# Retrieval gather regrouped into turns of two laps over all five accumulator slots, with one turn count per tile in place of separate front and back lap counts

A Trainium2 kernel in raw Bass, reviewed for correctness before it was run.

## The reference

~~~python
import numpy as np
import jax
import jax.numpy as jnp
def _softmax(x, axis=-1):
    return jax.nn.softmax(x, axis=axis)
def _gelu(x):
    return jax.nn.gelu(x, approximate=True)
def _silu(x):
    return jax.nn.silu(x)
def _sigmoid(x):
    return jax.nn.sigmoid(x)
def _layernorm(x, axis=-1, eps=1e-05):
    m = jnp.mean(x, axis=axis, keepdims=True)
    v = jnp.var(x, axis=axis, keepdims=True)
    return (x - m) / jnp.sqrt(v + eps)
def _scatter_add(tgt, idx, src, axis=0):
    return tgt.at[idx].add(src)
def _segment_sum(src, seg, n):
    return jax.ops.segment_sum(src, seg, n)
kernel_name = 'mk_rec_standalone_d1_rec_r8_f955ca'
def setup_inputs(seed: int=0):
    np.random.seed(seed)
    _w = jnp.asarray
    def _rec_inputs():
        import jax
        import jax.numpy as jnp
        _rk = jax.random.key(seed)
        r_user_rep = -0.000928989 + 1.00043 * jax.random.normal(jax.random.fold_in(_rk, 1), (512, 512), jnp.float32)
        r_indices = jnp.stack([jax.random.randint(jax.random.fold_in(jax.random.fold_in(_rk, 2), 0), (512,), 55, 99965, jnp.int32), jax.random.randint(jax.random.fold_in(jax.random.fold_in(_rk, 2), 1), (512,), 48, 12496, jnp.int32), jax.random.randint(jax.random.fold_in(jax.random.fold_in(_rk, 2), 2), (512,), 45, 99915, jnp.int32), jax.random.randint(jax.random.fold_in(jax.random.fold_in(_rk, 2), 3), (512,), 60, 99946, jnp.int32), jax.random.randint(jax.random.fold_in(jax.random.fold_in(_rk, 2), 4), (512,), 7, 99948, jnp.int32), jax.random.randint(jax.random.fold_in(jax.random.fold_in(_rk, 2), 5), (512,), 33, 99999, jnp.int32), jax.random.randint(jax.random.fold_in(jax.random.fold_in(_rk, 2), 6), (512,), 75, 99987, jnp.int32), jax.random.randint(jax.random.fold_in(jax.random.fold_in(_rk, 2), 7), (512,), 20, 99950, jnp.int32), jax.random.randint(jax.random.fold_in(jax.random.fold_in(_rk, 2), 8), (512,), 14, 99970, jnp.int32), jax.random.randint(jax.random.fold_in(jax.random.fold_in(_rk, 2), 9), (512,), 36, 99989, jnp.int32), jax.random.randint(jax.random.fold_in(jax.random.fold_in(_rk, 2), 10), (512,), 4, 99993, jnp.int32), jax.random.randint(jax.random.fold_in(jax.random.fold_in(_rk, 2), 11), (512,), 56, 99973, jnp.int32), jax.random.randint(jax.random.fold_in(jax.random.fold_in(_rk, 2), 12), (512,), 15, 99974, jnp.int32), jax.random.randint(jax.random.fold_in(jax.random.fold_in(_rk, 2), 13), (512,), 97, 99986, jnp.int32), jax.random.randint(jax.random.fold_in(jax.random.fold_in(_rk, 2), 14), (512,), 23, 99998, jnp.int32), jax.random.randint(jax.random.fold_in(jax.random.fold_in(_rk, 2), 15), (512,), 57, 99994, jnp.int32), jax.random.randint(jax.random.fold_in(jax.random.fold_in(_rk, 2), 16), (512,), 6, 12495, jnp.int32), jax.random.randint(jax.random.fold_in(jax.random.fold_in(_rk, 2), 17), (512,), 1, 12469, jnp.int32), jax.random.randint(jax.random.fold_in(jax.random.fold_in(_rk, 2), 18), (512,), 24, 99879, jnp.int32), jax.random.randint(jax.random.fold_in(jax.random.fold_in(_rk, 2), 19), (512,), 200, 99973, jnp.int32), jax.random.randint(jax.random.fold_in(jax.random.fold_in(_rk, 2), 20), (512,), 89, 12495, jnp.int32), jax.random.randint(jax.random.fold_in(jax.random.fold_in(_rk, 2), 21), (512,), 68, 99881, jnp.int32), jax.random.randint(jax.random.fold_in(jax.random.fold_in(_rk, 2), 22), (512,), 2, 99901, jnp.int32), jax.random.randint(jax.random.fold_in(jax.random.fold_in(_rk, 2), 23), (512,), 74, 12479, jnp.int32), jax.random.randint(jax.random.fold_in(jax.random.fold_in(_rk, 2), 24), (512,), 53, 99950, jnp.int32), jax.random.randint(jax.random.fold_in(jax.random.fold_in(_rk, 2), 25), (512,), 69, 99982, jnp.int32), jax.random.randint(jax.random.fold_in(jax.random.fold_in(_rk, 2), 26), (512,), 175, 99910, jnp.int32), jax.random.randint(jax.random.fold_in(jax.random.fold_in(_rk, 2), 27), (512,), 135, 99953, jnp.int32), jax.random.randint(jax.random.fold_in(jax.random.fold_in(_rk, 2), 28), (512,), 19, 99994, jnp.int32), jax.random.randint(jax.random.fold_in(jax.random.fold_in(_rk, 2), 29), (512,), 122, 99955, jnp.int32), jax.random.randint(jax.random.fold_in(jax.random.fold_in(_rk, 2), 30), (512,), 8, 99927, jnp.int32), jax.random.randint(jax.random.fold_in(jax.random.fold_in(_rk, 2), 31), (512,), 13, 99979, jnp.int32), jax.random.randint(jax.random.fold_in(jax.random.fold_in(_rk, 2), 32), (512,), 120, 99930, jnp.int32), jax.random.randint(jax.random.fold_in(jax.random.fold_in(_rk, 2), 33), (512,), 5, 99972, jnp.int32), jax.random.randint(jax.random.fold_in(jax.random.fold_in(_rk, 2), 34), (512,), 81, 99879, jnp.int32), jax.random.randint(jax.random.fold_in(jax.random.fold_in(_rk, 2), 35), (512,), 2, 99958, jnp.int32), jax.random.randint(jax.random.fold_in(jax.random.fold_in(_rk, 2), 36), (512,), 2, 99998, jnp.int32), jax.random.randint(jax.random.fold_in(jax.random.fold_in(_rk, 2), 37), (512,), 57, 99983, jnp.int32), jax.random.randint(jax.random.fold_in(jax.random.fold_in(_rk, 2), 38), (512,), 63, 99987, jnp.int32), jax.random.randint(jax.random.fold_in(jax.random.fold_in(_rk, 2), 39), (512,), 35, 99956, jnp.int32), jax.random.randint(jax.random.fold_in(jax.random.fold_in(_rk, 2), 40), (512,), 1, 12490, jnp.int32), jax.random.randint(jax.random.fold_in(jax.random.fold_in(_rk, 2), 41), (512,), 27, 99969, jnp.int32), jax.random.randint(jax.random.fold_in(jax.random.fold_in(_rk, 2), 42), (512,), 0, 12495, jnp.int32), jax.random.randint(jax.random.fold_in(jax.random.fold_in(_rk, 2), 43), (512,), 25, 99926, jnp.int32), jax.random.randint(jax.random.fold_in(jax.random.fold_in(_rk, 2), 44), (512,), 28, 99839, jnp.int32), jax.random.randint(jax.random.fold_in(jax.random.fold_in(_rk, 2), 45), (512,), 5, 99986, jnp.int32), jax.random.randint(jax.random.fold_in(jax.random.fold_in(_rk, 2), 46), (512,), 20, 99986, jnp.int32), jax.random.randint(jax.random.fold_in(jax.random.fold_in(_rk, 2), 47), (512,), 4, 99981, jnp.int32), jax.random.randint(jax.random.fold_in(jax.random.fold_in(_rk, 2), 48), (512,), 55, 99954, jnp.int32), jax.random.randint(jax.random.fold_in(jax.random.fold_in(_rk, 2), 49), (512,), 21, 99978, jnp.int32)], axis=1)
        return (r_user_rep, r_indices)
    r_user_rep, r_indices = _rec_inputs()
    def _L0_rec_setup():
        import jax, jax.numpy as jnp
        import numpy as np
        key = jax.random.key(seed)
        ks = jax.random.split(key, 6)
        B, K, V, H = (256, 50, 12500, 512)
        return {'user_rep': jax.random.normal(ks[0], (B, H), dtype=jnp.float32), 'indices': jax.random.randint(ks[1], (B, K), 0, V, dtype=jnp.int64), 'item_embeddings': jax.random.normal(ks[2], (V, H), dtype=jnp.float32), 'W_fuse': jax.random.normal(ks[3], (2 * H, H), dtype=jnp.float32) * (1.0 / np.sqrt(2 * H)), 'b_fuse': jnp.zeros((H,), dtype=jnp.float32), 'W_proj': jax.random.normal(ks[4], (H, V), dtype=jnp.float32) * (1.0 / np.sqrt(H)), 'b_proj': jnp.zeros((V,), dtype=jnp.float32)}
    _L0_rec_all = _L0_rec_setup()
    _L0_rec_in = {k: v for k, v in _L0_rec_all.items() if k in ('item_embeddings', 'W_fuse', 'b_fuse', 'W_proj', 'b_proj')}
    del _L0_rec_all
    return {'r_user_rep': r_user_rep, 'r_indices': r_indices, 'L0_rec_item_embeddings': _L0_rec_in['item_embeddings'], 'L0_rec_W_fuse': _L0_rec_in['W_fuse'], 'L0_rec_b_fuse': _L0_rec_in['b_fuse'], 'L0_rec_W_proj': _L0_rec_in['W_proj'], 'L0_rec_b_proj': _L0_rec_in['b_proj']}
def reference(r_user_rep, r_indices, L0_rec_item_embeddings, L0_rec_W_fuse, L0_rec_b_fuse, L0_rec_W_proj, L0_rec_b_proj):
    import jax
    import jax.numpy as jnp
    def _L0_rec_ref(user_rep, indices, item_embeddings, W_fuse, b_fuse, W_proj, b_proj):
        import jax, jax.numpy as jnp
        import numpy as np
        retrieved = jnp.mean(item_embeddings[indices], axis=1)
        fused_input = jnp.concatenate([user_rep, retrieved], axis=1)
        fused_rep = fused_input @ W_fuse + b_fuse
        logits = fused_rep @ W_proj + b_proj
        return logits
    y = _L0_rec_ref(r_user_rep, r_indices, L0_rec_item_embeddings, L0_rec_W_fuse, L0_rec_b_fuse, L0_rec_W_proj, L0_rec_b_proj)
    return y
_drawn_inputs = setup_inputs
def setup_inputs(seed=0):
    import zlib
    import numpy as np
    out = dict(_drawn_inputs(seed))
    spreads = {'L0_rec_b_fuse': (0.0, 0.1), 'L0_rec_b_proj': (0.0, 0.1)}
    factors = {}
    for name, (base, spread) in spreads.items():
        noise = np.random.default_rng([zlib.crc32(name.encode()), seed]).standard_normal(out[name].shape)
        drawn = base * np.exp(spread * noise) if base else spread * noise
        out[name] = jnp.asarray(drawn.astype(out[name].dtype))
    for name, factor in factors.items():
        out[name] = (out[name] * factor).astype(out[name].dtype)
    return out
~~~

## The kernel before

This version passed the check below.

~~~python
from contextlib import ExitStack
import concourse.bass as bass
from concourse import mybir
P = 128
F32 = mybir.dt.float32
F32R = mybir.dt.float32r
I32 = mybir.dt.int32
ALU = mybir.AluOpType
ACT = mybir.ActivationFunctionType
AX_X = mybir.AxisListType.X
ACC_SLOTS = 5
FRONT = 3
PARTS = (range(FRONT), range(FRONT, ACC_SLOTS))
MIN_LAPS = 4
CHUNK = 500
RESIDENT = 8
EARLY = 3
LATE = 6
AHEAD = 2
ROUND_F32 = float(2 ** 23)
def retrieval_scores(nc, user, indices, table, w_fuse, b_fuse, w_proj, b_proj, out):
    B, H = user.shape
    K = indices.shape[1]
    V = table.shape[0]
    TILES = B // P
    HK = H // P
    CHUNKS = V // CHUNK
    LAST = V - 1
    PAD = (K + 7) // 8 * 8
    PAIRS = RESIDENT // 2
    PHASE1 = TILES * RESIDENT
    assert B % P == 0 and H % P == 0 and V % CHUNK == 0 and K % ACC_SLOTS == 0 and TILES == 4 and HK == 4
    assert LATE == RESIDENT - 2 == TILES + 2 and LATE - EARLY <= TILES and RESIDENT % 2 == 0 and (CHUNKS - 1) % RESIDENT == 0 and CHUNKS > 2 * RESIDENT
    idx_dram = indices.rearrange("(t p) k -> p t k", p=P)
    user_dram = user.rearrange("(t p) h -> p t h", p=P)
    wf_dram = w_fuse.rearrange("(s k p) n -> s p k n", s=2, p=P)
    bf_dram = b_fuse.rearrange("(k p) -> p k", p=P)
    wp_dram = w_proj.rearrange("(k p) v -> k p v", p=P)
    bp_dram = b_proj.rearrange("(a v) -> a v", a=1)
    out_dram = out.rearrange("(t p) v -> t p v", p=P)
    with ExitStack() as ctx:
        def sb(name, shape, dt=F32):
            return ctx.enter_context(nc.sbuf_tensor(name, shape, dt))
        def sem(name):
            return ctx.enter_context(nc.semaphore(name))
        w_hi = sb("w_hi", [P, RESIDENT, HK, CHUNK], F32R)
        w_lo = sb("w_lo", [P, RESIDENT, HK, CHUNK], F32R)
        w_raw = sb("w_raw", [P, 2, HK, CHUNK])
        f_hi = sb("f_hi", [P, TILES, HK, P], F32R)
        f_lo = sb("f_lo", [P, TILES, HK, P], F32R)
        acc = sb("acc", [P, 2, ACC_SLOTS, H])
        early = sb("early", [P, 2, HK, 512])
        user_t = early[:, 0, :, 0:B]
        wf_user = early[:, 1, :, 0:H]
        bias = early[:, :, :, :].rearrange("p a k n -> p (a k) n")
        bias_rows = bias[0:RESIDENT, RESIDENT - 1, 0:CHUNK]
        user_sb = acc[:, 1, 0:TILES, :]
        wf_ret = sb("wf_ret", [P, HK, H])
        ret_t = sb("ret_t", [P, HK, P])
        last_row = sb("last_row", [P, H])
        bf_col = sb("bf_col", [P, HK])
        out_sb = sb("out_sb", [P, TILES, CHUNK])
        key = out_sb[:, 0, 0:TILES * K].rearrange("p (t k) -> p t k", k=K)
        flags = out_sb[:, 1, 0:TILES * K].rearrange("p (t k) -> p t k", k=K)
        key_left = out_sb[:, 2, 0:2 * K].rearrange("p (a k) -> p a k", k=K)
        ones_row = out_sb[0:1, 3, 0:P]
        ident = sb("ident", [P, P])
        pool_mark = sb("pool_mark", [1, 1])
        idx = sb("idx", [P, TILES, K], I32)
        key_sorted = sb("key_sorted", [P, PAD])
        rows = sb("rows", [P, TILES, PAD], I32)
        lap_rows = sb("lap_rows", [P, ACC_SLOTS], I32)
        n_inner = sb("n_inner", [P, TILES])
        laps_f = sb("laps_f", [1, 2, TILES])
        laps_i = sb("laps_i", [1, 2, TILES], I32)
        n_left = sb("n_left", [P, TILES])
        banks = [ctx.enter_context(nc.psum_tensor(f"bank{i}", [P, 512], F32)) for i in range(8)]
        fused_ps = banks[0:HK]
        tr_ps = banks[4]
        pair_ps = banks[5:7]
        small_ps = banks[7]
        phase2_ps = fused_ps
        idx_landed = sem("idx_landed")
        user_landed = sem("user_landed")
        wf_user_landed = sem("wf_user_landed")
        wf_ret_landed = sem("wf_ret_landed")
        last_landed = sem("last_landed")
        last_spread = sem("last_spread")
        last_ready = sem("last_ready")
        bf_landed = sem("bf_landed")
        w_landed = [[sem(f"w_landed{e}_{k}") for k in range(HK)] for e in range(2)]
        bias_rows_landed = sem("bias_rows_landed")
        bias_spread = sem("bias_spread")
        bias_ready = sem("bias_ready")
        bias_landed = sem("bias_landed")
        out_stored = [sem(f"out_stored{t}") for t in range(TILES)]
        gathered = [[sem(f"gathered{t}_{s}") for s in range(ACC_SLOTS)] for t in range(TILES)]
        lap_rows_set = [[sem(f"lap_rows_set{t}_{part}") for part in range(2)] for t in range(TILES)]
        sum_landed = sem("sum_landed")
        gathers_issued = sem("gathers_issued")
        pool_const = sem("pool_const")
        ident_ready = sem("ident_ready")
        ones_ready = sem("ones_ready")
        dve_step = sem("dve_step")
        rows_ready = sem("rows_ready")
        counted = sem("counted")
        counts_moved = sem("counts_moved")
        laps_ready = sem("laps_ready")
        laps_spread = sem("laps_spread")
        user_turned = sem("user_turned")
        user_t_ready = sem("user_t_ready")
        user_fused = sem("user_fused")
        summed = sem("summed")
        ret_turned = sem("ret_turned")
        ret_ready = sem("ret_ready")
        fused = sem("fused")
        f_hi_ready = sem("f_hi_ready")
        f_ready = sem("f_ready")
        hi_ready = sem("hi_ready")
        lo_ready = sem("lo_ready")
        projected = sem("projected")
        evacuated = sem("evacuated")
        def out_slot(t, c):
            if t == 0:
                return c % (RESIDENT - 1) % TILES
            return c % 2 if t % 2 == 0 else TILES - 1 - c % 2
        def stored_before(t, e):
            return sum(out_slot(u, c) == (e if t == TILES else out_slot(t, e)) for u in range(t) for c in range(RESIDENT))
        def phase2_all(engine, ahead, body):
            step = ahead // 2
            for base in range(PAIRS, CHUNKS // 2, PAIRS):
                for a, b, d in ((0, PAIRS - step, step), (PAIRS - step, PAIRS, step - PAIRS)):
                    inside = min(b, (CHUNKS - 1) // 2 - step - base)
                    if inside > a:
                        with engine.Fori(a, inside) as j:
                            for e in range(2):
                                body(base + j, e, j, j + d)
                    for j in range(max(a, inside), b):
                        for e in range(2):
                            body(base + j, e, j, j + d if 2 * (base + j) + e + ahead < CHUNKS else None)
            body(CHUNKS // 2, 0, 0, None)
        def bias_ps(c):
            return pair_ps[c] if c < 2 else small_ps
        def laps(engine, t):
            return (engine.value_load(laps_i[0:1, 0, t:t + 1], min_val=MIN_LAPS - 2, max_val=K // ACC_SLOTS - 2),
                    engine.value_load(laps_i[0:1, 1, t:t + 1], min_val=MIN_LAPS - 1, max_val=K // ACC_SLOTS))
        block = ctx.enter_context(nc.Block())
        @block.sync
        def _(sp):
            def load_unit(pair, e, k, wait=True):
                if wait:
                    sp.wait_ge(lo_ready, pair * (2 * HK) + (e - 2) * HK + k + 1)
                sp.dma_start(w_raw[:, e, k, :], wp_dram[k, :, bass.ds((2 * pair + e) * CHUNK, CHUNK)])\
                  .then_inc(w_landed[e][k], 16)
            def load_bias(c, slot):
                sp.dma_start(bias[:, bass.ds(slot, 1), 0:CHUNK],
                             bp_dram[:, bass.ds(c * CHUNK, CHUNK)].unsqueeze(1).to_broadcast([P, 1, CHUNK]))\
                  .then_inc(bias_landed, 16)
            def store(t, c, group, slot):
                sp.wait_ge(evacuated, group + 1)
                sp.dma_start(out_dram[t, :, bass.ds(c * CHUNK, CHUNK)], out_sb[:, slot, :])\
                  .then_inc(out_stored[slot], 16)
            def after_gather(lap, s):
                sp.wait_ge(gathered[0][s], 16 * (lap + 1))
            def load_wf_ret(k):
                sp.dma_start(wf_ret[:, k, :], wf_dram[1, :, k, :]).then_inc(wf_ret_landed, 16)
            sp.dma_start(idx[:], idx_dram).then_inc(idx_landed, 16)
            sp.dma_start(last_row[0:1, :], table[LAST:V, :]).then_inc(last_landed, 16)
            for k in range(HK):
                after_gather(0, k + 1)
                load_unit(0, 0, k, wait=False)
            for k in range(HK):
                after_gather(2 + k // 2, 2 * (k % 2))
                load_wf_ret(k)
            for c in range(1, EARLY + 2):
                if c == 2:
                    sp.wait_ge(user_fused, HK)
                    sp.dma_start(bias_rows, b_proj[0:RESIDENT * CHUNK].rearrange("(c n) -> c n", n=CHUNK))\
                      .then_inc(bias_rows_landed, 16)
                for k in range(HK):
                    load_unit(c // 2, c % 2, k, wait=c >= 2)
            def load_chunk(c):
                for k in range(HK):
                    load_unit(c // 2, c % 2, k)
            for c in range(EARLY + 2, LATE):
                load_chunk(c)
            sp.wait_ge(gathers_issued, 2)
            for c in range(LATE, RESIDENT):
                store(0, c - LATE, c - LATE, out_slot(0, c - LATE))
                load_chunk(c)
            for c in range(RESIDENT - LATE, RESIDENT - 1):
                store(0, c, c, out_slot(0, c))
            store(1, 0, RESIDENT - 1, out_slot(1, 0))
            store(0, RESIDENT - 1, RESIDENT, out_slot(0, RESIDENT - 1))
            store(1, 1, RESIDENT + 1, out_slot(1, 1))
            def store_tile(t, a, b):
                with sp.Fori(a, b) as j:
                    for e in range(2):
                        store(t, 2 * j + e, t * RESIDENT + 2 * j + e, out_slot(t, e))
            store_tile(1, 1, PAIRS)
            store_tile(2, 0, PAIRS - 2)
            sp.wait_ge(gathers_issued, TILES)
            for c in range(RESIDENT, RESIDENT + 2):
                load_chunk(c)
            store_tile(2, PAIRS - 2, PAIRS)
            t = TILES - 1
            for j in range(RESIDENT):
                store(t, j, t * RESIDENT + j, out_slot(t, j))
                load_unit(PAIRS + 1, j // HK, j % HK)
                if j < 2 + AHEAD:
                    if j:
                        sp.wait_ge(bias_landed, 16 * j)
                    load_bias(RESIDENT + j, j)
            def phase2(pair, e, ring, ring_ahead):
                c = 2 * pair + e
                for t in range(TILES):
                    store(t, c, TILES * c + t, t)
                    if ring_ahead is not None:
                        load_unit(pair + 1 + AHEAD // 2, e, t)
                        if t == 0:
                            sp.wait_ge(bias_landed, 16 * (c + AHEAD + 2 - RESIDENT))
                            load_bias(c + AHEAD + 2, 2 * ring_ahead + e)
            phase2_all(sp, AHEAD + 2, phase2)
            for t in range(TILES):
                sp.wait_ge(out_stored[t], 16 * (CHUNKS - RESIDENT + stored_before(TILES, t)))
        @block.gpsimd
        def _(pool):
            nc.gpsimd.memset(ident[:], 0.0).then_inc(pool_const, 1)
            nc.gpsimd.memset(ones_row, 1.0).then_inc(ones_ready, 1)
            pool.wait_ge(pool_const, 1)
            nc.gpsimd.affine_select(out=ident[:], in_=ident[:], compare_op=ALU.not_equal, fill=1.0, base=0,
                                    pattern=[[-1, P]], channel_multiplier=1).then_inc(ident_ready, 1)
            def gather(t, s, column, **how):
                return nc.gpsimd.indirect_dma_start(
                    out=acc[:, t % 2, s, :], out_offset=None, in_=table,
                    in_offset=bass.IndirectOffsetOnAxis(ap=column, axis=0), **how)
            for t in range(TILES):
                pool.wait_ge(rows_ready, 1 if t == 0 else PAD // 8 + t)
                if t == 1:
                    pool.wait_ge(user_turned, HK)
                if t >= 2:
                    pool.wait_ge(ret_turned, t - 1)
                for s in range(ACC_SLOTS):
                    gather(t, s, rows[:, t, s:s + 1]).then_inc(gathered[t][s], 16)
                for s in PARTS[0]:
                    pool.wait_ge(gathered[t][s], 16)
                    gather(t, s, rows[:, t, ACC_SLOTS + s:ACC_SLOTS + s + 1], compute_op=ALU.add)\
                        .then_inc(gathered[t][s], 16)
                if t == 0:
                    pool.wait_ge(laps_ready, 1)
                    pool.wait_ge(rows_ready, PAD // 8)
                def add_part(part, lap):
                    slots = PARTS[part]
                    for s in slots:
                        pool.wait_ge(gathered[t][s], lap * 16)
                        pool.sem_inc(sum_landed, 1)
                    nc.gpsimd.tensor_copy(lap_rows[:, slots[0]:slots[-1] + 1],
                                          rows[:, t, bass.ds(lap * ACC_SLOTS + slots[0], len(slots))])\
                      .then_inc(lap_rows_set[t][part], 1)
                    pool.wait_ge(lap_rows_set[t][part], lap + (part - 1))
                    pool.sem_inc(sum_landed, 1)
                    for s in slots:
                        gather(t, s, lap_rows[:, s:s + 1], compute_op=ALU.add).then_inc(gathered[t][s], 16)
                fronts_less_2, backs = laps(pool, t)
                with pool.Fori(1, fronts_less_2) as lap:
                    add_part(1, lap)
                    add_part(0, lap + 1)
                with pool.Fori(fronts_less_2, backs) as lap:
                    add_part(1, lap)
                add_part(0, fronts_less_2 + 1)
                nc.gpsimd.memset(pool_mark[:], 0.0).then_inc(gathers_issued, 1)
        @block.scalar
        def _(act):
            def split_hi(pair, e, slot, free=None, units=range(HK)):
                for k in units:
                    act.wait_ge(w_landed[e][k], pair * 16 + 16)
                    if free is not None and k == 0:
                        act.wait_ge(projected, free)
                    nc.scalar.copy(w_hi[:, bass.ds(slot, 1), k, :], w_raw[:, e, k:k + 1, :]).then_inc(hi_ready, 1)
            act.dma_start(user_sb, user_dram).then_inc(user_landed, 16)
            act.dma_start(wf_user, wf_dram[0]).then_inc(wf_user_landed, 16)
            with nc.allow_non_contiguous_dma(reason="512 words, once"):
                act.dma_start(bf_col[:], bf_dram).then_inc(bf_landed, 16)
            for k in range(HK):
                act.wait_ge(user_turned, k + 1)
                nc.scalar.copy(user_t[:, k, :], banks[k][:, :]).then_inc(user_t_ready, 1)
            def spread_bias(c):
                act.wait_ge(bias_spread, c + 1)
                nc.scalar.copy(bias[:, c, 0:CHUNK], bias_ps(c)[:, 0:CHUNK]).then_inc(bias_ready, 1)
            def mean(t):
                act.wait_ge(ret_turned, t + 1)
                if t:
                    act.wait_ge(fused, HK * t)
                nc.scalar.mul(ret_t[:], tr_ps[:, :].rearrange("p (k n) -> p k n", k=HK), 1.0 / K)\
                  .then_inc(ret_ready, 1)
            def fused_hi(t, k):
                act.wait_ge(fused, HK * t + k + 1)
                nc.scalar.activation(f_hi[:, t, k, :], fused_ps[k][:, t * P:(t + 1) * P], ACT.Identity,
                                     bias=bf_col[:, k:k + 1]).then_inc(f_hi_ready, 1)
            act.wait_ge(last_spread, 1)
            nc.scalar.copy(last_row[:], pair_ps[0][:, :]).then_inc(last_ready, 1)
            split_hi(0, 0, 0)
            mean(0)
            act.wait_ge(bf_landed, 16)
            for k in range(HK):
                split_hi(0, 1, 1, units=(k,))
                fused_hi(0, k)
            for c in range(2):
                spread_bias(c)
            for c in range(2, LATE):
                split_hi(c // 2, c % 2, c)
                spread_bias(c)
            spread_bias(LATE)
            mean(1)
            split_hi(LATE // 2, 0, LATE)
            for k in range(HK):
                fused_hi(1, k)
            split_hi(LATE // 2, 1, LATE + 1)
            spread_bias(LATE + 1)
            for t in range(2, TILES):
                mean(t)
                for k in range(HK):
                    fused_hi(t, k)
            with act.Fori(0, PAIRS) as j:
                for e in range(2):
                    split_hi(j + PAIRS, e, 2 * j + e, 2 * j + (TILES - 1) * RESIDENT + e + 1)
            with act.Fori(0, PAIRS) as j:
                for e in range(2):
                    split_hi(j + 2 * PAIRS, e, 2 * j + e, j * (2 * TILES) + PHASE1 + TILES * (e + 1))
            split_hi(CHUNKS // 2, 0, 0, PHASE1 + TILES * RESIDENT + TILES)
        @block.vector
        def _(dve):
            steps = [0]
            def then(instruction):
                steps[0] += 1
                instruction.then_inc(dve_step, 1)
                dve.wait_ge(dve_step, steps[0])
            def split_lo(e, slot, k, count):
                dve.wait_ge(hi_ready, count)
                nc.vector.tensor_tensor(w_lo[:, bass.ds(slot, 1), k, :], w_raw[:, e, k:k + 1, :],
                                        w_hi[:, bass.ds(slot, 1), k, :].bitcast(F32), ALU.subtract)\
                  .then_inc(lo_ready, 1)
            def sort(t):
                src = key[:, t, :]
                for n in range(PAD // 8):
                    top = key_sorted[:, 8 * n:8 * n + 8]
                    then(nc.vector.max(top, src))
                    if t == 0:
                        nc.vector.tensor_scalar(rows[:, t, 8 * n:8 * n + 8], top, -1.0, float(LAST),
                                                ALU.mult, ALU.add).then_inc(rows_ready, 1)
                    if n < PAD // 8 - 1:
                        rest = key_left[:, n % 2, :]
                        then(nc.vector.match_replace(out=rest, in_to_replace=top, in_values=src, imm_value=0.0))
                        src = rest
                if t:
                    nc.vector.tensor_scalar(rows[:, t, :], key_sorted[:], -1.0, float(LAST), ALU.mult, ALU.add)\
                      .then_inc(rows_ready, 1)
                dve.wait_ge(rows_ready, PAD // 8 + t)
            dve.wait_ge(idx_landed, 16)
            then(nc.vector.tensor_scalar(key, idx[:], 0.0, float(V), ALU.is_lt, ALU.mult))
            then(nc.vector.tensor_tensor(key, key, idx[:], ALU.add))
            then(nc.vector.tensor_scalar(key, key, 0.0, float(LAST), ALU.max, ALU.min))
            then(nc.vector.tensor_scalar(key, key, -1.0, float(LAST), ALU.mult, ALU.add))
            sort(0)
            then(nc.vector.tensor_scalar(flags, key, 0.0, None, ALU.is_gt))
            nc.vector.tensor_reduce(n_inner[:], flags, AX_X, ALU.add).then_inc(counted, 1)
            dve.wait_ge(counts_moved, 1)
            fronts, backs = laps_f[:, 0, :], laps_f[:, 1, :]
            then(nc.vector.tensor_reduce(fronts, small_ps[0:1, :].rearrange("a (t p) -> a t p", p=P), AX_X, ALU.max))
            longest = float(ACC_SLOTS * (MIN_LAPS - 1) + 1)
            then(nc.vector.tensor_scalar(fronts, fronts, longest, 1.0 / ACC_SLOTS, ALU.max, ALU.mult))
            then(nc.vector.tensor_scalar(backs, fronts, 0.5 - (0.5 + FRONT) / ACC_SLOTS, ROUND_F32, ALU.add, ALU.add))
            then(nc.vector.tensor_scalar(fronts, fronts, 0.5 - 0.5 / ACC_SLOTS - 2.0, ROUND_F32, ALU.add, ALU.add))
            then(nc.vector.tensor_scalar(laps_f[:], laps_f[:], ROUND_F32, None, ALU.subtract))
            nc.vector.tensor_copy(laps_i[:], laps_f[:]).then_inc(laps_ready, 1)
            dve.wait_ge(laps_spread, 1)
            then(nc.vector.tensor_scalar(n_left[:], small_ps[:, 0:TILES], -float(FRONT), float(K - 2 * FRONT),
                                         ALU.mult, ALU.add))
            then(nc.vector.scalar_tensor_tensor(n_left[:], small_ps[:, TILES:2 * TILES], -float(ACC_SLOTS - FRONT),
                                                n_left[:], ALU.mult, ALU.add))
            def split_chunk(c):
                for k in range(HK):
                    split_lo(c % 2, c, k, HK * c + k + 1)
            for t in range(1, TILES):
                sort(t)
            split_chunk(0)
            def add_up(t, slots):
                if 0 in slots and t == 0:
                    dve.wait_ge(last_ready, 1)
                total = acc[:, t % 2, 0, :]
                fronts_less_2, backs = laps(dve, t)
                for s in slots:
                    landed = fronts_less_2 * 16 + 32 if s in PARTS[0] else backs * 16
                    dve.wait_ge(gathered[t][s], landed)
                    if s == 0:
                        then(nc.vector.scalar_tensor_tensor(total, last_row[:], n_left[:, t:t + 1], total,
                                                            ALU.mult, ALU.add))
                    elif s < ACC_SLOTS - 1:
                        then(nc.vector.tensor_tensor(total, total, acc[:, t % 2, s, :], ALU.add))
                    else:
                        nc.vector.tensor_tensor(total, total, acc[:, t % 2, s, :], ALU.add).then_inc(summed, 1)
            def fused_lo(t, k):
                dve.wait_ge(f_hi_ready, HK * t + k + 1)
                nc.vector.scalar_tensor_tensor(f_lo[:, t, k, :], fused_ps[k][:, t * P:(t + 1) * P],
                                               bf_col[:, k:k + 1], f_hi[:, t, k, :].bitcast(F32),
                                               ALU.add, ALU.subtract).then_inc(f_ready, 1)
            def evacuate(ps, group, slot, bias_slot, stored=None):
                dve.wait_ge(projected, group + 1)
                if stored is not None:
                    dve.wait_ge(out_stored[slot], stored)
                nc.vector.tensor_tensor(out_sb[:, slot:slot + 1, :], ps[:, 0:CHUNK].unsqueeze(1),
                                        bias[:, bass.ds(bias_slot, 1), 0:CHUNK], ALU.add).then_inc(evacuated, 1)
            def evacuate_first(c, group=None):
                group = c if group is None else group
                dve.wait_ge(bias_ready, c + 1)
                before = [out_slot(0, a) for a in range(c)].count(out_slot(0, c))
                evacuate(pair_ps[group % 2], group, out_slot(0, c), c, 16 * before if before else None)
            def evacuate_pair(t, j, parts=(0, 1)):
                for e in parts:
                    evacuate(pair_ps[e], t * RESIDENT + 2 * j + e, out_slot(t, e), 2 * j + e,
                             16 * (stored_before(t, e) + j))
            add_up(0, range(ACC_SLOTS))
            dve.wait_ge(bf_landed, 16)
            for k in range(HK):
                split_lo(1, 1, k, HK + k + 1)
                fused_lo(0, k)
            split_chunk(2)
            for c in range(TILES):
                evacuate_first(c)
                if c + EARLY < LATE:
                    split_chunk(c + EARLY)
            add_up(1, range(ACC_SLOTS))
            evacuate_first(TILES)
            split_chunk(LATE)
            evacuate_first(TILES + 1)
            for k in range(HK):
                fused_lo(1, k)
            split_chunk(LATE + 1)
            evacuate_first(RESIDENT - 2)
            evacuate(pair_ps[1], RESIDENT - 1, out_slot(1, 0), 0, 16 * stored_before(1, 0))
            evacuate_first(RESIDENT - 1, RESIDENT)
            evacuate_pair(1, 0, (1,))
            for t in range(1, TILES - 1):
                with dve.Fori(1 if t == 1 else 0, PAIRS - 2) as j:
                    evacuate_pair(t, j)
                add_up(t + 1, range(2))
                evacuate_pair(t, PAIRS - 2, (0,))
                add_up(t + 1, range(2, ACC_SLOTS))
                evacuate_pair(t, PAIRS - 2, (1,))
                evacuate_pair(t, PAIRS - 1, (0,))
                for k in range(HK):
                    fused_lo(t + 1, k)
                evacuate_pair(t, PAIRS - 1, (1,))
            for j in range(RESIDENT):
                evacuate_pair(TILES - 1, j // 2, (j % 2,))
                split_lo(j // HK, j // HK, j % HK, HK * RESIDENT + j + 1)
            def phase2(pair, e, ring, ring_ahead):
                c = 2 * pair + e
                dve.wait_ge(bias_landed, 16 * (c - RESIDENT + 1))
                for t in range(TILES):
                    evacuate(phase2_ps[t], TILES * c + t, t, 2 * ring + e,
                             16 * (c - RESIDENT + stored_before(TILES, t)))
                    if ring_ahead is not None:
                        split_lo(e, 2 * ring_ahead + e, t, HK * (c + AHEAD) + t + 1)
            phase2_all(dve, AHEAD, phase2)
        @block.tensor
        def _(pe):
            pe.wait_ge(ident_ready, 1)
            pe.wait_ge(user_landed, 16)
            for k in range(HK):
                for t in range(TILES):
                    m = nc.tensor.transpose(banks[k][:, t * P:(t + 1) * P], user_sb[:, t, k * P:(k + 1) * P], ident[:])
                m.then_inc(user_turned, 1)
            pe.wait_ge(counted, 1)
            for t in range(TILES):
                m = nc.tensor.matmul(small_ps[0:1, t * P:(t + 1) * P], n_inner[:, t:t + 1], ident[:],
                                     start=True, stop=True)
            m.then_inc(counts_moved, 1)
            pe.wait_ge(ones_ready, 1)
            pe.wait_ge(laps_ready, 1)
            nc.tensor.matmul(small_ps[:, 0:2 * TILES], ones_row, laps_f[:, :, :].rearrange("a b t -> a (b t)"),
                             start=True, stop=True).then_inc(laps_spread, 1)
            pe.wait_ge(last_landed, 16)
            nc.tensor.matmul(pair_ps[0][:, :], ones_row, last_row[0:1, :], start=True, stop=True)\
              .then_inc(last_spread, 1)
            pe.wait_ge(user_t_ready, HK)
            pe.wait_ge(gathered[0][0], 16)
            pe.wait_ge(wf_user_landed, 16)
            for n in range(HK):
                for k in range(HK):
                    m = nc.tensor.matmul(fused_ps[n][:, :], wf_user[:, k, n * P:(n + 1) * P], user_t[:, k, :],
                                         start=(k == 0), stop=(k == HK - 1))
                m.then_inc(user_fused, 1)
            def spread_bias(c):
                if c == 0:
                    pe.wait_ge(bias_rows_landed, 16)
                if c > 2:
                    pe.wait_ge(bias_ready, c)
                nc.tensor.matmul(bias_ps(c)[:, 0:CHUNK], ident[0:RESIDENT, c:c + 1].to_broadcast([RESIDENT, P]),
                                 bias_rows, start=True, stop=True).then_inc(bias_spread, 1)
            def turn_sum(t):
                pe.wait_ge(summed, t + 1)
                if t:
                    pe.wait_ge(ret_ready, t)
                for k in range(HK):
                    m = nc.tensor.transpose(tr_ps[:, k * P:(k + 1) * P], acc[:, t % 2, 0, k * P:(k + 1) * P], ident[:])
                m.then_inc(ret_turned, 1)
            def fuse(t):
                pe.wait_ge(ret_ready, t + 1)
                if t == 0:
                    pe.wait_ge(wf_ret_landed, 16 * HK)
                for n in range(HK):
                    for k in range(HK):
                        m = nc.tensor.matmul(fused_ps[n][:, t * P:(t + 1) * P], wf_ret[:, k, n * P:(n + 1) * P],
                                             ret_t[:, k, :], start=False, stop=(k == HK - 1), skip_group_check=True)
                    m.then_inc(fused, 1)
            def project(t, slot, ps, free=None, halfway=None):
                if free is not None:
                    pe.wait_ge(evacuated, free)
                for k in range(HK):
                    if halfway and k == HK // 2:
                        halfway()
                    hi, lo = w_hi[:, bass.ds(slot, 1), k, :], w_lo[:, bass.ds(slot, 1), k, :]
                    for f, w, first in ((f_hi, hi, k == 0), (f_hi, lo, False), (f_lo, hi, False)):
                        m = nc.tensor.matmul(ps[:, 0:CHUNK].unsqueeze(1), f[:, t, k, :], w, start=first,
                                             stop=(f is f_lo and k == HK - 1))
                m.then_inc(projected, 1)
            def project_pair(t, j, parts=(0, 1), halfway=None):
                for e in parts:
                    project(t, 2 * j + e, pair_ps[e], t * RESIDENT + 2 * j + e - 1, halfway)
            turn_sum(0)
            fuse(0)
            for c in range(2):
                spread_bias(c)
            pe.wait_ge(f_ready, HK)
            for c in range(RESIDENT):
                if 2 <= c + 1 < RESIDENT:
                    spread_bias(c + 1)
                if c == LATE:
                    turn_sum(1)
                    fuse(1)
                if c < 2:
                    pe.wait_ge(bias_ready, c + 1)
                if c == RESIDENT - 1:
                    pe.wait_ge(f_ready, HK * 2)
                    project(1, 0, pair_ps[1], c - 1)
                pe.wait_ge(lo_ready, HK * (c + 1))
                group = c if c < RESIDENT - 1 else c + 1
                project(0, c, pair_ps[group % 2], group - 1 if c >= 2 else None)
            project_pair(1, 0, (1,))
            for t in range(1, TILES):
                pe.wait_ge(f_ready, HK * (t + 1))
                with pe.Fori(1 if t == 1 else 0, PAIRS - 1) as j:
                    project_pair(t, j)
                if t == TILES - 1:
                    project_pair(t, PAIRS - 1)
                else:
                    project_pair(t, PAIRS - 1, (0,), lambda: turn_sum(t + 1))
                    fuse(t + 1)
                    project_pair(t, PAIRS - 1, (1,))
            def phase2(c, slot):
                pe.wait_ge(lo_ready, HK * (c + 1))
                for t in range(TILES):
                    project(t, slot, phase2_ps[t], TILES * c + t - TILES + 1)
            for base in range(RESIDENT, CHUNKS - 1, RESIDENT):
                with pe.Fori(0, RESIDENT) as j:
                    phase2(base + j, j)
            phase2(CHUNKS - 1, 0)
_INS = ["r_user_rep", "r_indices", "L0_rec_item_embeddings", "L0_rec_W_fuse", "L0_rec_b_fuse", "L0_rec_W_proj",
        "L0_rec_b_proj"]
def kernel(**inputs):
    import numpy as np
    import concourse.bacc as bacc
    from concourse.bass_utils import run_bass_kernel_spmd
    nc = bacc.Bacc("TRN2", target_bir_lowering=False, num_devices=1, dynamic_dma_scratch_size=8192)
    arrays, args = {}, []
    for name in _INS:
        a = np.ascontiguousarray(inputs[name])
        arrays[name] = a
        args.append(nc.dram_tensor(name, a.shape, mybir.dt.from_np(a.dtype), kind="ExternalInput").ap())
    shape = (inputs["r_user_rep"].shape[0], inputs["L0_rec_W_proj"].shape[1])
    args.append(nc.dram_tensor("logits", shape, F32, kind="ExternalOutput").ap())
    retrieval_scores(nc, *args)
    r = run_bass_kernel_spmd(nc, [arrays], core_ids=[0])
    return r.results[0]["logits"]
~~~

## The change

The kernel sums the sorted embedding rows of each user tile with accumulating indirect gathers, and skips the tail of indices that all clamp to the last table row. This version drops the split between front and back slots. Every tile runs a whole number of turns, each of two laps over five slots, so one count per tile drives the Pool loop, the VectorE waits and the correction by `n_left`. The row offsets are staged in a `lap_rows` tile with one half for each lap of a turn.

~~~diff
--- before.py
+++ after.py
@@ -8,11 +8,11 @@
 ALU = mybir.AluOpType
 ACT = mybir.ActivationFunctionType
 AX_X = mybir.AxisListType.X
 ACC_SLOTS = 5
-FRONT = 3
-PARTS = (range(FRONT), range(FRONT, ACC_SLOTS))
-MIN_LAPS = 4
+LAPS = 2
+TURN = LAPS * ACC_SLOTS
+MIN_TURNS = 2
 CHUNK = 500
 RESIDENT = 8
 EARLY = 3
 LATE = 6
@@ -28,9 +28,9 @@
     LAST = V - 1
     PAD = (K + 7) // 8 * 8
     PAIRS = RESIDENT // 2
     PHASE1 = TILES * RESIDENT
-    assert B % P == 0 and H % P == 0 and V % CHUNK == 0 and K % ACC_SLOTS == 0 and TILES == 4 and HK == 4
+    assert B % P == 0 and H % P == 0 and V % CHUNK == 0 and K % TURN == 0 and TILES == 4 and HK == 4
     assert LATE == RESIDENT - 2 == TILES + 2 and LATE - EARLY <= TILES and RESIDENT % 2 == 0 and (CHUNKS - 1) % RESIDENT == 0 and CHUNKS > 2 * RESIDENT
     idx_dram = indices.rearrange("(t p) k -> p t k", p=P)
     user_dram = user.rearrange("(t p) h -> p t h", p=P)
     wf_dram = w_fuse.rearrange("(s k p) n -> s p k n", s=2, p=P)
@@ -68,12 +68,12 @@
         pool_mark = sb("pool_mark", [1, 1])
         idx = sb("idx", [P, TILES, K], I32)
         key_sorted = sb("key_sorted", [P, PAD])
         rows = sb("rows", [P, TILES, PAD], I32)
-        lap_rows = sb("lap_rows", [P, ACC_SLOTS], I32)
+        lap_rows = sb("lap_rows", [P, LAPS, ACC_SLOTS], I32)
         n_inner = sb("n_inner", [P, TILES])
-        laps_f = sb("laps_f", [1, 2, TILES])
-        laps_i = sb("laps_i", [1, 2, TILES], I32)
+        turns_f = sb("turns_f", [1, TILES])
+        turns_i = sb("turns_i", [1, TILES], I32)
         n_left = sb("n_left", [P, TILES])
         banks = [ctx.enter_context(nc.psum_tensor(f"bank{i}", [P, 512], F32)) for i in range(8)]
         fused_ps = banks[0:HK]
         tr_ps = banks[4]
@@ -94,9 +94,9 @@
         bias_ready = sem("bias_ready")
         bias_landed = sem("bias_landed")
         out_stored = [sem(f"out_stored{t}") for t in range(TILES)]
         gathered = [[sem(f"gathered{t}_{s}") for s in range(ACC_SLOTS)] for t in range(TILES)]
-        lap_rows_set = [[sem(f"lap_rows_set{t}_{part}") for part in range(2)] for t in range(TILES)]
+        lap_rows_set = [sem(f"lap_rows_set{t}") for t in range(TILES)]
         sum_landed = sem("sum_landed")
         gathers_issued = sem("gathers_issued")
         pool_const = sem("pool_const")
         ident_ready = sem("ident_ready")
@@ -104,10 +104,10 @@
         dve_step = sem("dve_step")
         rows_ready = sem("rows_ready")
         counted = sem("counted")
         counts_moved = sem("counts_moved")
-        laps_ready = sem("laps_ready")
-        laps_spread = sem("laps_spread")
+        turns_ready = sem("turns_ready")
+        turns_spread = sem("turns_spread")
         user_turned = sem("user_turned")
         user_t_ready = sem("user_t_ready")
         user_fused = sem("user_fused")
         summed = sem("summed")
@@ -140,11 +140,8 @@
                             body(base + j, e, j, j + d if 2 * (base + j) + e + ahead < CHUNKS else None)
             body(CHUNKS // 2, 0, 0, None)
         def bias_ps(c):
             return pair_ps[c] if c < 2 else small_ps
-        def laps(engine, t):
-            return (engine.value_load(laps_i[0:1, 0, t:t + 1], min_val=MIN_LAPS - 2, max_val=K // ACC_SLOTS - 2),
-                    engine.value_load(laps_i[0:1, 1, t:t + 1], min_val=MIN_LAPS - 1, max_val=K // ACC_SLOTS))
         block = ctx.enter_context(nc.Block())
         @block.sync
         def _(sp):
             def load_unit(pair, e, k, wait=True):
@@ -241,34 +238,28 @@
                 if t >= 2:
                     pool.wait_ge(ret_turned, t - 1)
                 for s in range(ACC_SLOTS):
                     gather(t, s, rows[:, t, s:s + 1]).then_inc(gathered[t][s], 16)
-                for s in PARTS[0]:
+                if t == 0:
+                    pool.wait_ge(rows_ready, 2)
+                for s in range(ACC_SLOTS):
                     pool.wait_ge(gathered[t][s], 16)
                     gather(t, s, rows[:, t, ACC_SLOTS + s:ACC_SLOTS + s + 1], compute_op=ALU.add)\
                         .then_inc(gathered[t][s], 16)
                 if t == 0:
-                    pool.wait_ge(laps_ready, 1)
+                    pool.wait_ge(turns_ready, 1)
                     pool.wait_ge(rows_ready, PAD // 8)
-                def add_part(part, lap):
-                    slots = PARTS[part]
-                    for s in slots:
-                        pool.wait_ge(gathered[t][s], lap * 16)
-                        pool.sem_inc(sum_landed, 1)
-                    nc.gpsimd.tensor_copy(lap_rows[:, slots[0]:slots[-1] + 1],
-                                          rows[:, t, bass.ds(lap * ACC_SLOTS + slots[0], len(slots))])\
-                      .then_inc(lap_rows_set[t][part], 1)
-                    pool.wait_ge(lap_rows_set[t][part], lap + (part - 1))
-                    pool.sem_inc(sum_landed, 1)
-                    for s in slots:
-                        gather(t, s, lap_rows[:, s:s + 1], compute_op=ALU.add).then_inc(gathered[t][s], 16)
-                fronts_less_2, backs = laps(pool, t)
-                with pool.Fori(1, fronts_less_2) as lap:
-                    add_part(1, lap)
-                    add_part(0, lap + 1)
-                with pool.Fori(fronts_less_2, backs) as lap:
-                    add_part(1, lap)
-                add_part(0, fronts_less_2 + 1)
+                turns = pool.value_load(turns_i[0:1, t:t + 1], min_val=MIN_TURNS, max_val=K // TURN)
+                with pool.Fori(1, turns) as turn:
+                    for lap in range(LAPS):
+                        first = (turn * LAPS + lap) * ACC_SLOTS
+                        nc.gpsimd.tensor_copy(lap_rows[:, lap, :], rows[:, t, bass.ds(first, ACC_SLOTS)])\
+                          .then_inc(lap_rows_set[t], 1)
+                        pool.wait_ge(lap_rows_set[t], turn * LAPS + (lap + 1 - LAPS))
+                        for s in range(ACC_SLOTS):
+                            pool.wait_ge(gathered[t][s], turn * (16 * LAPS) + 16 * lap)
+                            pool.sem_inc(sum_landed, 1)
+                            gather(t, s, lap_rows[:, lap, s:s + 1], compute_op=ALU.add).then_inc(gathered[t][s], 16)
                 nc.gpsimd.memset(pool_mark[:], 0.0).then_inc(gathers_issued, 1)
         @block.scalar
         def _(act):
             def split_hi(pair, e, slot, free=None, units=range(HK)):
@@ -364,35 +355,31 @@
             sort(0)
             then(nc.vector.tensor_scalar(flags, key, 0.0, None, ALU.is_gt))
             nc.vector.tensor_reduce(n_inner[:], flags, AX_X, ALU.add).then_inc(counted, 1)
             dve.wait_ge(counts_moved, 1)
-            fronts, backs = laps_f[:, 0, :], laps_f[:, 1, :]
-            then(nc.vector.tensor_reduce(fronts, small_ps[0:1, :].rearrange("a (t p) -> a t p", p=P), AX_X, ALU.max))
-            longest = float(ACC_SLOTS * (MIN_LAPS - 1) + 1)
-            then(nc.vector.tensor_scalar(fronts, fronts, longest, 1.0 / ACC_SLOTS, ALU.max, ALU.mult))
-            then(nc.vector.tensor_scalar(backs, fronts, 0.5 - (0.5 + FRONT) / ACC_SLOTS, ROUND_F32, ALU.add, ALU.add))
-            then(nc.vector.tensor_scalar(fronts, fronts, 0.5 - 0.5 / ACC_SLOTS - 2.0, ROUND_F32, ALU.add, ALU.add))
-            then(nc.vector.tensor_scalar(laps_f[:], laps_f[:], ROUND_F32, None, ALU.subtract))
-            nc.vector.tensor_copy(laps_i[:], laps_f[:]).then_inc(laps_ready, 1)
-            dve.wait_ge(laps_spread, 1)
-            then(nc.vector.tensor_scalar(n_left[:], small_ps[:, 0:TILES], -float(FRONT), float(K - 2 * FRONT),
+            then(nc.vector.tensor_reduce(turns_f[:], small_ps[0:1, :].rearrange("a (t p) -> a t p", p=P), AX_X, ALU.max))
+            then(nc.vector.tensor_scalar(turns_f[:], turns_f[:], float(TURN * MIN_TURNS), 1.0 / TURN,
+                                         ALU.max, ALU.mult))
+            then(nc.vector.tensor_scalar(turns_f[:], turns_f[:], 0.5 - 0.5 / TURN, ROUND_F32, ALU.add, ALU.add))
+            then(nc.vector.tensor_scalar(turns_f[:], turns_f[:], ROUND_F32, None, ALU.subtract))
+            nc.vector.tensor_copy(turns_i[:], turns_f[:]).then_inc(turns_ready, 1)
+            dve.wait_ge(turns_spread, 1)
+            then(nc.vector.tensor_scalar(n_left[:], small_ps[:, 0:TILES], -float(TURN), float(K),
                                          ALU.mult, ALU.add))
-            then(nc.vector.scalar_tensor_tensor(n_left[:], small_ps[:, TILES:2 * TILES], -float(ACC_SLOTS - FRONT),
-                                                n_left[:], ALU.mult, ALU.add))
             def split_chunk(c):
                 for k in range(HK):
                     split_lo(c % 2, c, k, HK * c + k + 1)
             for t in range(1, TILES):
                 sort(t)
             split_chunk(0)
             def add_up(t, slots):
-                if 0 in slots and t == 0:
-                    dve.wait_ge(last_ready, 1)
+                if 0 in slots:
+                    add_up.turns = dve.value_load(turns_i[0:1, t:t + 1], min_val=MIN_TURNS, max_val=K // TURN)
+                    if t == 0:
+                        dve.wait_ge(last_ready, 1)
                 total = acc[:, t % 2, 0, :]
-                fronts_less_2, backs = laps(dve, t)
                 for s in slots:
-                    landed = fronts_less_2 * 16 + 32 if s in PARTS[0] else backs * 16
-                    dve.wait_ge(gathered[t][s], landed)
+                    dve.wait_ge(gathered[t][s], add_up.turns * (16 * LAPS))
                     if s == 0:
                         then(nc.vector.scalar_tensor_tensor(total, last_row[:], n_left[:, t:t + 1], total,
                                                             ALU.mult, ALU.add))
                     elif s < ACC_SLOTS - 1:
@@ -476,16 +463,15 @@
                 m = nc.tensor.matmul(small_ps[0:1, t * P:(t + 1) * P], n_inner[:, t:t + 1], ident[:],
                                      start=True, stop=True)
             m.then_inc(counts_moved, 1)
             pe.wait_ge(ones_ready, 1)
-            pe.wait_ge(laps_ready, 1)
-            nc.tensor.matmul(small_ps[:, 0:2 * TILES], ones_row, laps_f[:, :, :].rearrange("a b t -> a (b t)"),
-                             start=True, stop=True).then_inc(laps_spread, 1)
+            pe.wait_ge(turns_ready, 1)
+            nc.tensor.matmul(small_ps[:, 0:TILES], ones_row, turns_f[:], start=True, stop=True).then_inc(turns_spread, 1)
             pe.wait_ge(last_landed, 16)
             nc.tensor.matmul(pair_ps[0][:, :], ones_row, last_row[0:1, :], start=True, stop=True)\
               .then_inc(last_spread, 1)
             pe.wait_ge(user_t_ready, HK)
-            pe.wait_ge(gathered[0][0], 16)
+            pe.wait_ge(gathered[0][0], 16 * LAPS)
             pe.wait_ge(wf_user_landed, 16)
             for n in range(HK):
                 for k in range(HK):
                     m = nc.tensor.matmul(fused_ps[n][:, :], wf_user[:, k, n * P:(n + 1) * P], user_t[:, k, :],
~~~

## The check

The check is the build for the chip, then a run in the instruction-level simulator with its race detector on. The run must end, and the outputs must be finite and agree with the reference within bounds. The ways it can end:

A. it passes
B. a data race: two accesses to the same memory (SBUF, PSUM or DRAM) that nothing orders, a PSUM bank conflict among them
C. a semaphore race: a wait that different increments can meet, or an increment or clear that is not ordered with a wait and can change what the wait sees
D. deadlock or hang: instructions wait on each other for ever, whether the build finds the cycle, the simulator stops, or the run times out
E. NaN or inf turns up in an output or on the way
F. wrong values: finite, but they differ from the reference by more than the check allows
G. a read of memory that was never written or still holds another tile's data, or an access out of bounds
H. the build refuses the kernel: no space, an operand or instruction that the hardware rules do not allow, or a check of the builder such as low-precision accumulation
I. the chip stops the program with an error

## The review, before the run

**Gather counts.** A slot receives two gathers outside the loop and two in each of the `turns - 1` trips, which is `2*turns` gathers or `32*turns` increments. VectorE waits for `add_up.turns * (16 * LAPS)`, which is the same number. Inside the loop the wait `turn * (16 * LAPS) + 16 * lap` is 32, 48, 64 and so on. Each accumulate therefore starts only after the previous one on its slot has landed. No two DMAs share a `gathered` semaphore in flight.

**Fixed thresholds elsewhere.** SP's `after_gather(2 + k // 2, ...)` needs up to 64. `MIN_TURNS = 2` guarantees four gathers per slot, which is exactly 64. PE's new wait `16 * LAPS` is 32, reached by the second lap. That lap needs only `rows_ready` at 2 and the first gather. Nothing before it on Pool depends on later PE work, so there is no cycle.

**Turn count.** `max(n, 20) * 0.1 + 0.45`, rounded through 2^23, gives 2 for 20, 3 for 21 and for 30, 4 for 31, and 5 for 50. This is the ceiling and stays within `min_val=2, max_val=5`. `Fori(1, turns)` makes at least one trip.

**Correction.** The loop consumes the first `10*turns` sorted entries. The remaining `50 - 10*turns` are the last row on every partition, because the count is the tile's maximum. `n_left` computes `-10*turns + 50`, as needed.

**Offsets.** The second lap reads columns 5 to 9. The first sort round fills only 0 to 7, and the added `pool.wait_ge(rows_ready, 2)` covers up to 15. The last copy starts at `(4*2+1)*5 = 45` and ends at 50, inside `PAD = 56`.

**`lap_rows` reuse.** This area deserves the least trust. The copy is waited on with `turn * LAPS + (lap + 1 - LAPS)`, which is 1, 2, 3, 4, matching one increment per copy.
- Rewriting half 0 in turn `u` follows lap 1 of turn `u-1`, whose waits prove that the lap 0 gathers landed.
- Rewriting half 1 follows lap 0 of the same turn, whose waits of `32*u` prove that the previous lap 1 landed.
- Across tiles, the last lap 1 gathers of tile t are not waited on directly before tile t+1 rewrites half 1. The passing version had the same shape: its last part gathers against the next tile's `tensor_copy`, both on Pool with later gathers waited on in between. This adds no new exposure.

**Accumulator reuse.** Tile 1 waits on `user_turned`, and tiles 2 and 3 wait on `ret_turned, t - 1`. Both are unchanged and sufficient for `acc[:, t % 2]`.

**PSUM `small_ps`.** PE overwrites the counts only after `turns_ready`, which follows the VectorE reduction. VectorE reads columns 0:4 after `turns_spread`. PE's later bias spreads into the bank come after `f_ready`, hence after `n_left`. Each of these matmuls is its own `start=True` group, and nothing accumulates there.

**Value loads.** Pool loads `turns_i` after `turns_ready`. VectorE loads it after `turns_spread`, which implies the integer copy finished. `add_up.turns` is set whenever slot 0 is in the call. The later `range(2, ACC_SLOTS)` call belongs to the same tile, with no loop or reload between.

**Space and shapes.** SBUF use is about 220.2 thousand bytes per partition. That compares with 221,184 left after the 8192-byte DMA scratch, from the 224 KiB per partition in the Trainium skill's "SBUF — State Buffer". `lap_rows` grows by only 20 bytes. The `[1, 4]` reduce, matmul and copy shapes agree. Four semaphores are removed, and no old name is left in use.

**Remaining doubts.** If the builder took the dynamic loop variable's maximum as 5 rather than 4, the slice would reach 60, past 56. The static loops that index `bias` and the resident weights up to their last slot rely on an exclusive bound, so this is unlikely. A stricter view of the cross-tile offset reuse would already have failed the earlier version.

Chances: A 87%, B 4%, C 1%, D 2%, E 0.5%, F 2%, G 1%, H 2%, I 0.5%.

Forecast: A

## The result

The version passed the check.

## Why

The version passed. No run with a part left out is shown, so most of the reasons below come from counting in the code. The passing earlier version carries weight in one place, the reuse of `lap_rows` across tiles.

**Gather counts.** Each slot of a tile gets two gathers outside the loop. `pool.Fori(1, turns)` adds two per trip over `turns - 1` trips, so there are `2 * turns` gathers and `32 * turns` increments. VectorE waits for `add_up.turns * (16 * LAPS)`, the same number. Inside the loop, `turn * (16 * LAPS) + 16 * lap` is 32 and 48 in the first trip, then 64 and 80. Each accumulate is therefore issued only after the previous gather on its slot has landed. A threshold one lap lower could have left two read-modify-writes of one slot in flight.

**Offset staging.** The copy into `lap_rows` now comes before the waits on `gathered`, so a tile's gathers could still be using the offsets. The second half closes this.
- Half 0 in turn `u` follows lap 1 of turn `u-1`, whose waits of `32u - 16` show that lap 0 of turn `u-1` landed.
- Half 1 follows lap 0 of turn `u`, whose waits of `32u` show that the previous lap 1 landed.

With one half, every copy after a tile's first would rewrite offsets of gathers not yet known to be done. The copy itself is ordered before its gathers by `turn * LAPS + (lap + 1 - LAPS)`, which is 1, 2, 3 and so on, one per copy.

**Wider second lap.** It now reads columns 5 to 9, where the old three slots stopped at column 7. For tile 0 each sort round fills eight columns, so `pool.wait_ge(rows_ready, 2)` is needed. Without it, columns 8 and 9 could be read before they were written.

**Fixed thresholds elsewhere.** `after_gather(2 + k // 2, 2 * (k % 2))` needs up to 64 on tile 0. Two turns give exactly 64, and `float(TURN * MIN_TURNS)` clamps the count so that there are never fewer. PE's `16 * LAPS` is 32, which Pool reaches before it waits for `turns_ready`. PE has already sent `counts_moved` when it comes to this wait, so no cycle forms.

**Turn count and correction.** The rounding adds 0.45, so 20 gives 2 (from 2.45) and 21 gives 3 (from 2.55). The result is the ceiling, with a margin of 0.05 on each side. `n_left` is `50 - 10 * turns`, the number of sorted entries left out. All of those are the last row, because `turns` covers the tile's largest count.

**`small_ps`.** PE writes the turn counts over the old counts only after `turns_ready`, which follows the VectorE reduction in program order. Its later bias spreads into that bank come after `f_ready`, hence after `n_left` was computed.

**Not settled.** When tile t+1 rewrites half 1, no line of Pool waits directly for tile t's last lap 1 gathers. The earlier version had the same gap: tile t's last part 1 gathers against the next tile's `add_part(1, 1)`. Both versions passed, but nothing shows whether the detector orders the offset read or does not track it. The turn counts that the check's inputs reached are not shown either.

## On a chip

The cross-tile rewrite of half 1 of `lap_rows` is an open point on a chip (not run): by the code, once the previous tile's last lap 1 gathers are issued, Pool waits on none of that tile's `gathered` semaphores before the rewrite. The Trainium skill's "GPSIMD Engine Reference" says that consecutive Pool instructions are no barrier between the Q7 cores, so program order alone may not protect offsets that an earlier gather still reads. How long a gather reads its offsets is not shown.

## The review in hindsight

The forecast was right. Two steps decided it. The first was the count of `2*turns` gathers per slot, set against VectorE's wait and SP's fixed threshold of 64. The second was the trip-by-trip trace of both halves of `lap_rows`, with 32u for one half and the lap 1 waits for the other. The review also checked that the wider second lap reads past the first eight sorted columns and that the added `rows_ready` wait covers them.

One step is weaker than the rest. The cross-tile reuse was closed with "This adds no new exposure". That is an argument from the earlier pass and names no ordering line. It was fair as a forecast, and the review itself called this area the least trusted, but it does not show that the accesses are ordered.

Of the change in size, the space check gave only the growth of `lap_rows`, 20 bytes. `turns_f` and `turns_i` together take 32 bytes less than the old pair, so before any padding the change shrinks SBUF use by 12 bytes. This made no difference to the result.

## What to carry to other kernels

When a loop is regrouped, recount the increments per semaphore as a formula in the trip count. Compare it with every wait, including fixed thresholds on other engines that rely on a minimum number of trips. When a staging copy moves ahead of the waits that used to protect it, find for each buffer half the wait that shows its last reader finished, and repeat this across the outer loop. When a step reads more columns than before, check that the producer's progress wait grew with it.
